# A change to a kernel

A Trainium2 kernel in raw Bass. Each change is traced through the code before it is run; then its result is given, and at the end why.

## The inputs

From the reference program:

~~~python
kernel_name = 'mk_gnn_resnorm_d2_gnn_r32_fd75a5'
~~~

The reference program's inputs, by name, type and shape:

~~~text
x: float32 [3125, 256]
src: int32 [53125]
dst: int32 [53125]
edge_type_200: int32 [53125]
L0_gnn_rel_emb: float32 [200, 256]
L0_gnn_weight_neighbor: float32 [256, 256]
L0_gnn_a: float32 [768, 1]
L0_gnn_W3: float32 [768, 768]
L0_gnn_loop_weight: float32 [256, 256]
L0_gnn_evolve_loop_weight: float32 [256, 256]
L1_gnn_W_self: float32 [256, 256]
L1_gnn_W_neigh: float32 [256, 256]
~~~

## The kernel

This version passes the check below. Parts that the changes do not touch are left out, as marked.

~~~python
from contextlib import ExitStack
import concourse.bass as bass
from concourse import mybir
def gnn_two_layers(nc, x, src, dst, etype, rel_emb, w_neighbor, a, w3, loop_w, evolve_w, w_self, w_neigh, out):
    f32, i32, bf16 = mybir.dt.float32, mybir.dt.int32, mybir.dt.bfloat16
    ALU, ACT, AX = mybir.AluOpType, mybir.ActivationFunctionType, mybir.AxisListType
    RMAX = bass.bass_isa.ReduceOp.max
    P = 128
    N, D = x.shape
    E = src.shape[0]
    R = rel_emb.shape[0]
    KD = D // P
    NT = -(-N // P)
    TAIL = N - (NT - 1) * P
    NPAD = NT * P
    EFULL = E // P
    EREM = E - EFULL * P
    GT = 8
    SLOTS = 4
    NG = -(-(EFULL + 1) // (GT * SLOTS)) * SLOTS
    ITERS = NG // SLOTS
    NE = NG * GT
    LOOK = 2
    RC = 4
    RP = NE // RC
    STAGES = NG + LOOK
    ROW0 = 272
    NACC = N + P
    TOPK = 32
    EPS = 1e-5
    LOWEST = -3.4028234663852886e38
    MAXPASS = NT
    X0 = 4
    score_bank = (0, 1, 2, 4, 5, 6, 0)
    LT = max(NT, 2 * ITERS)
    SC = 512
    table0 = nc.dram_tensor("table0", (NPAD, ROW0), f32).ap()
    table1 = nc.dram_tensor("table1", (NPAD, D), f32).ap()
    ctx = ExitStack()
    with ctx:
        def sb(name, shape, dt=f32):
            return ctx.enter_context(nc.sbuf_tensor(name, shape, dt))
        def sem(name):
            return ctx.enter_context(nc.semaphore(name))
# ... lines 45 to 51 left out
        sums = sb("sums", [P, 4, NACC])
        dst_score = sb("dst_score", [P, NACC])
        rel_score = sb("rel_score", [P, R])
        rows = sb("rows", [P, SLOTS, GT, ROW0])
# ... lines 56 to 98 left out
        def in_rows(*shape):
            n = 1
            for d in shape:
                n *= d
            at = flat_used[0]
            flat_used[0] += n
            assert flat_used[0] <= SLOTS * GT * ROW0
            names = "abcd"[:len(shape)]
            return rows_flat[:, at:at + n].rearrange(f"p ({' '.join(names)}) -> p {' '.join(names)}",
                                                     **dict(zip(names, shape)))
# ... lines 109 to 131 left out
        ps = [ctx.enter_context(nc.psum_tensor(f"ps{b}", [P, 512], f32)) for b in range(8)]
# ... lines 133 to 143 left out
        s_w3a = sem("s_w3a")
        s_dscore = sem("s_dscore")
        s_dscore_sb = sem("s_dscore_sb")
        s_w = sem("s_w")
        s_w_plus = sem("s_w_plus")
# ... lines 149 to 157 left out
        s_relp = sem("s_relp")
        s_setup = sem("s_setup")
        s_xs = sem("s_xs")
        s_xt = sem("s_xt")
# ... lines 162 to 193 left out
        class Layer:
            def __init__(self, tag):
                self.base = sem(f"base_ready{tag}")
                self.staged = sem(f"staged{tag}")
                self.allowed = sem(f"allowed{tag}")
# ... lines 199 to 210 left out
                self.summed = sem(f"summed{tag}")
                self.added = sem(f"added{tag}")
        L0, L1 = Layer("0"), Layer("1")
        def over_tiles(eng, step, head=4):
            loops = (NT - 3 - head) // 4
            for T in range(head):
                step(T, T % 2, T // 2, T % 4, T // 4)
            with eng.Fori(0, loops) as it:
                for h in range(head, head + 4):
                    step(eng.snap(it * 4 + h), h % 2, it * 2 + h // 2, h % 4, it + h // 4)
            for T in range(head + 4 * loops, NT):
                step(T, T % 2, T // 2, T % 4, T // 4)
        def known(T, test):
            return isinstance(T, int) and test(T)
        def free_of(eng, done, T):
            if not known(T, lambda t: t < 2):
                eng.wait_ge(done, T - 1)
        def tile_cols(T):
            return bass.ds(T * P, P)
# ... lines 230 to 243 left out
            def load_more(k):
                if k < 6 - KD:
                    sp.dma_start(w3_rest[:, k, :], w3_rows[:, KD + k, :]).then_inc(s_w3, 16)
                elif k == 6 - KD:
                    sp.dma_start(rel_sb[:, 0, :], rel_emb[0:P, :]).then_inc(s_rel, 16)
                    sp.dma_start(rel_sb[0:R - P, 1, :], rel_emb[P:R, :]).then_inc(s_rel, 16)
                elif k == 7 - KD:
                    sp.dma_start(w_loops[:, :, 0:D], loop_w.rearrange("(c p) f -> p c f", p=P)).then_inc(s_w, 16)
                    sp.dma_start(w_loops[:, :, D:2 * D], evolve_w.rearrange("(c p) f -> p c f", p=P)).then_inc(s_w, 16)
                elif k == 8 - KD:
                    sp.dma_start(w_l1[:, :, 0:D], w_self.rearrange("(c p) f -> p c f", p=P)).then_inc(s_w, 16)
                    sp.dma_start(w_l1[:, :, D:2 * D], w_neigh.rearrange("(c p) f -> p c f", p=P)).then_inc(s_w, 16)
            def store_table0(T, u, before, f, before4):
                sp.wait_ge(s_tab_sb, T + 1)
                sp.dma_start(table0[tile_cols(T), :], tab_out[:, f, :]).then_inc(s_t0[f], 16)
                if isinstance(T, int):
                    load_more(T)
            over_tiles(sp, store_table0, head=2 * X0)
            def store_table1(T, u, before, f, before4):
                sp.wait_ge(s_sparse, T + 1)
                sp.dma_start(table1[tile_cols(T), :], sparse[:, f, :]).then_inc(s_t1[f], 16)
            over_tiles(sp, store_table1)
            def store_out(T, u, before, f, before4):
                sp.wait_ge(s_fout, T + 1)
                if known(T, lambda t: t == NT - 1):
                    sp.dma_start(out[(NT - 1) * P:N, :], outs[0:TAIL, f, :]).then_inc(s_out[f], 16)
                else:
                    sp.dma_start(out[tile_cols(T), :], outs[:, f, :]).then_inc(s_out[f], 16)
# ... lines 272 to 275 left out
        def _(pool):
            for k, pad in enumerate((N, 0, 0)):
                pool.memset(edge_rows[:, k, RC - 1, :], pad).then_inc(s_pads, 1)
            pool.memset(rel_sb, 0.0).then_inc(s_pads, 1)
            pool.memset(x_sb[:, NT - 1:LT, :], 0.0).then_inc(s_pads, 1)
            pool.memset(ident[:], 0.0).then_inc(s_ident, 1)
            pool.iota(iota_i, pattern=[[1, 256]], base=0, channel_multiplier=0).then_inc(s_ones, 1)
            pool.wait_ge(s_ident, 1)
            pool.affine_select(out=ident[:], in_=ident[:], compare_op=ALU.not_equal, fill=1.0, base=0,
                               pattern=[[-1, P]], channel_multiplier=1).then_inc(s_ident, 1)
            pool.memset(dst_score[:, NPAD:NACC], 0.0).then_inc(s_zero, 1)
            pool.memset(sums[:], 0.0).then_inc(s_zero, 1)
            if LT > NT:
                pool.memset(xT[:, :, NPAD:LT * P], 0.0).then_inc(s_zero, 1)
            pool.wait_ge(s_span, 1)
            pool.partition_all_reduce(span[:].rearrange("p a g -> p (a g)"),
# ... lines 292 to 309 left out
            def gather(L, table, width):
                with pool.Fori(0, n_pass) as p:
                    with pool.Fori(0, ITERS) as it:
                        for s in range(SLOTS):
                            g = it * SLOTS + s
                            if L is L0 and s == 2:
                                pool.wait_ge(s_setup, 1)
                            pool.wait_ge(L.staged, p * STAGES + g + 1)
                            pool.wait_ge(L.summed, p * NG + g + 1)
                            pool.sem_inc(L.allowed, 1)
                            for k in range(GT):
                                pool.indirect_dma_start(
                                    out=rows[:, s, k, 0:width], out_offset=None, in_=table,
                                    in_offset=bass.IndirectOffsetOnAxis(ap=idx_slot[s][:, k:k + 1], axis=0),
                                ).then_inc(L.gathered[s], 16)
            for f in range(4):
                pool.wait_ge(s_t0[f], 16 * len(range(f, NT, 4)))
            gather(L0, table0, ROW0)
            def join(T, u):
                pool.wait_ge(s_parts, T + 1)
                pool.tensor_tensor(yb[:, u, 0, :], yb[:, u, 0, :], yb[:, u, 1, :], ALU.add).then_inc(s_half, 1)
                pool.wait_ge(s_half, T + 1)
                pool.tensor_tensor(yb[:, u, 3, :], yb[:, u, 0, :], yb[:, u, 2, :], ALU.add).then_inc(s_joined, 1)
            def middle(T, u, before, f, before4):
                if not known(T, lambda t: t + 2 >= NT):
                    join(T + 2, u)
            join(0, 0)
            join(1, 1)
            over_tiles(pool, middle)
            pool.wait_ge(s_acc, NT)
            pool.memset(sums[:, 0:KD, :], 0.0).then_inc(s_rezero, 1)
            for f in range(4):
                pool.wait_ge(s_t1[f], 16 * len(range(f, NT, 4)))
            gather(L1, table1, D)
        @block.scalar
        def _(act):
            def first_copy_in(T, u):
                if known(T, lambda t: t == X0):
                    act.wait_ge(s_x[3], 16)
                if known(T, lambda t: t == 2 * X0):
                    act.wait_ge(s_x[1], 16 * ((NT - 1 - 2 * X0) // 2))
                    act.wait_ge(s_x[2], 16)
                free_of(act, s_xt, T)
                nc.scalar.copy(xs[:, u, :], x_sb[:, bass.ds(T, 1), :].rearrange("p t f -> p (t f)")
                               ).then_inc(s_xs, 1)
            def first_transposed(T, u):
                act.wait_ge(s_xt, T + 1)
                free_of(act, s_tab_ps, T)
                free_of(act, s_xT, T)
                nc.scalar.copy(xTs[:, u, :, :].rearrange("p c n -> p (c n)"), ps[6 + u][:, 0:D]).then_inc(s_xTs, 1)
            def first(T, u, before, f, before4):
                if not known(T, lambda t: t + 1 >= NT):
                    first_transposed(T + 1, 1 - u)
                if known(T, lambda t: t == 2 * X0 - 2):
                    first_copy_in(2 * X0, 0)
                if not known(T, lambda t: t + 3 == 2 * X0 or t + 3 >= NT):
                    first_copy_in(T + 3, 1 - u)
            act.wait_ge(s_eps, 1)
            nc.scalar.activation(eps_t[:], ones[:, 0:1], ACT.Identity, scale=EPS)
            act.wait_ge(s_pads, 3)
            for k, e in enumerate((dst, src, etype)):
                whole = (RC - 1) * RP * P
                act.dma_start(edge_rows[:, k, 0:RC - 1, :],
                              e[0:whole].rearrange("(c r i) -> r c i", c=RC - 1, i=P)).then_inc(s_edges, 16)
                more = EFULL - (RC - 1) * RP
                act.dma_start(edge_rows[0:more, k, RC - 1, :],
                              e[whole:EFULL * P].rearrange("(r i) -> r i", i=P)).then_inc(s_edges, 16)
                act.dma_start(edge_rows[more:more + 1, k, RC - 1, 0:EREM],
                              e[EFULL * P:E].rearrange("(r i) -> r i", r=1)).then_inc(s_edges, 16)
            act.wait_ge(s_x[0], 16)
            first_copy_in(0, 0)
            first_copy_in(1, 1)
            first_transposed(0, 0)
            first_copy_in(2, 0)
            over_tiles(act, first, head=2 * X0)
            def stage(L, s, g):
                nc.scalar.copy(idx_slot[s][:], idx_tab[:, bass.ds(g * GT, GT)])
                nc.scalar.copy(tab_slot[:, s, :, :], tabs[:, :, bass.ds(g * GT, GT)]).then_inc(L.staged, 1)
            def stage_first(L, p):
                act.wait_ge(L.base, p + 1)
                for g in range(LOOK):
                    stage(L, g, g)
            act.wait_ge(s_passes, 1)
            n_pass = act.value_load(passes_i[0:1, 0:1], min_val=1, max_val=MAXPASS)
            stage_first(L0, 0)
            act.wait_ge(s_dscore, 1)
            for b in range(3):
                nc.scalar.copy(dst_score[:, b * SC:(b + 1) * SC], ps[score_bank[b]][:, :])
            act.drain()
            act.sem_inc(s_dscore_sb, 1)
            act.wait_ge(s_dscore, 2)
            for b in range(3, 5):
                nc.scalar.copy(dst_score[:, b * SC:(b + 1) * SC], ps[score_bank[b]][:, :])
            act.drain()
            act.sem_inc(s_dscore_sb, 1)
            def loop_in(T):
                nc.scalar.copy(loop_xT, xT[:, :, tile_cols(T)]).then_inc(s_loop_in, 1)
            def loop_out(T):
                act.wait_ge(s_loop_ps, T + 1)
                nc.scalar.copy(x_sb[:, bass.ds(T, 1), :].rearrange("p t f -> p (t f)"), ps[2][:, 0:D])
                nc.scalar.copy(xT[:, :, tile_cols(T)], ps[2][:, D:2 * D].rearrange("p (c n) -> p c n", c=KD))
            def edge_pass(p, messages):
                with act.Fori(0, ITERS) as it:
                    for s in range(SLOTS):
                        g = it * SLOTS + s
                        act.wait_ge(L0.score, p * NG + g + 1)
                        nc.scalar.activation(sc[:, s % 2, 2, :], sc[:, s % 2, 1, :], ACT.Exp).then_inc(L0.alpha, 1)
                        act.wait_ge(L0.summed, p * NG + g + SLOTS - 1)
                        stage(L0, (s + LOOK) % SLOTS, g + LOOK)
                        act.wait_ge(L0.staged, p * STAGES + g + 1)
                        for k in range(GT):
                            nc.scalar.activation(hot_rel[:, s % 2, k, 0:R], iota[:, 0:R], ACT.Abs,
                                                 bias=tab_slot[:, s, 2, k:k + 1])
                        act.drain()
                        nc.scalar.activation(hot_rel[:, s % 2, :, 0:R], hot_rel[:, s % 2, :, 0:R], ACT.Relu,
                                             bias=ones[:, 0:1], scale=-1.0).then_inc(L0.hot_rel, 1)
                        if messages and s % 2 == 0:
                            loop_in(it * 2 + s // 2)
                        act.wait_ge(L0.hot_dst, p * NG + g + 1)
                        nc.scalar.copy(hot_dst_b[:, s % 2, :, :], hot_dst[:, s % 2, :, :]).then_inc(L0.hot_dst_b, 1)
                        if messages and s % 2 == 1:
                            loop_out(it * 2 + s // 2)
                stage_first(L0, p + 1)
            act.wait_ge(s_dscore, 3)
            edge_pass(0, True)
            with act.If(n_pass > 1):
                with act.Fori(1, n_pass) as p:
                    edge_pass(p, False)
            act.end_ifs()
            def copy_sums(T, u):
                free_of(act, s_agg, T)
                nc.scalar.copy(acc_s[:, u, :, :], sums[:, :, tile_cols(T)]).then_inc(s_acc, 1)
            def parts(T, u):
                act.wait_ge(s_mask, T + 1)
                nc.scalar.activation(yb[:, u, 0, :], x_sb[:, bass.ds(T, 1), :].rearrange("p t f -> p (t f)"),
                                     ACT.Identity, scale=has_edges[:, u, 0:1])
                nc.scalar.activation(yb[:, u, 1, :].rearrange("p (c n) -> p c n", c=KD), xT[:, :, tile_cols(T)],
                                     ACT.Identity, scale=has_edges[:, u, 1:2])
                nc.scalar.activation(yb[:, u, 2, :], ps[0 + u][:, 0:D], ACT.Relu).then_inc(s_parts, 1)
            def deviation(T, u):
                act.wait_ge(s_var, T + 1)
                nc.scalar.activation(col[:, u, 0:1], mv[:, u, 1:2], ACT.Sqrt, bias=eps_t[:]).then_inc(s_std, 1)
            def neighbours_out(T, u, f):
                act.wait_ge(s_l1, T + 1)
                if not known(T, lambda t: t < 4):
                    act.wait_ge(s_sparse, T - 3)
                nc.scalar.copy(hn[:, f, :], ps[6 + u][:, D:2 * D]).then_inc(s_hn, 1)
            def residual_out(T, u):
                nc.scalar.copy(x_sb[:, bass.ds(T, 1), :].rearrange("p t f -> p (t f)"), ps[6 + u][:, 0:D]
                               ).then_inc(s_res, 1)
            def middle(T, u, before, f, before4):
                act.wait_ge(s_rstd, T + 1)
                nc.scalar.activation(x1s[:, u, :], yb[:, u, 3, :], ACT.Identity, bias=col[:, u, 2:3],
                                     scale=col[:, u, 1:2]).then_inc(s_x1, 1)
                act.wait_ge(s_x1t, T + 1)
                free_of(act, s_l1, T)
                nc.scalar.copy(x1Ts[:, u, :], ps[4 + u][:, 0:D]).then_inc(s_x1T, 1)
                if not known(T, lambda t: t + 2 >= NT):
                    parts(T + 2, u)
                if not known(T, lambda t: t + 1 >= NT):
                    deviation(T + 1, 1 - u)
                if not known(T, lambda t: t == 0):
                    neighbours_out(T - 1, 1 - u, (f - 1) % 4)
                    residual_out(T - 1, 1 - u)
                if not known(T, lambda t: t + 4 >= NT):
                    copy_sums(T + 4, u)
            nc.scalar.activation(root[:], ones[:, 0:1], ACT.Sqrt)
            act.wait_ge(L0.added, n_pass * (NG + 1) + 1)
            for T in range(2):
                copy_sums(T, T)
            for T in range(2):
                parts(T, T)
                copy_sums(T + 2, T)
            deviation(0, 0)
            stage_first(L1, 0)
            over_tiles(act, middle, head=5)
            neighbours_out(NT - 1, (NT - 1) % 2, (NT - 1) % 4)
            residual_out(NT - 1, (NT - 1) % 2)
            with act.Fori(0, n_pass) as p:
                with act.Fori(0, ITERS) as it:
                    for s in range(SLOTS):
                        g = it * SLOTS + s
                        act.wait_ge(L1.summed, p * NG + g + SLOTS - 1)
                        stage(L1, (s + LOOK) % SLOTS, g + LOOK)
                stage_first(L1, p + 1)
            def copy_last(T, f):
                if not known(T, lambda t: t < 4):
                    act.wait_ge(s_fagg, T - 3)
                nc.scalar.copy(acc_last[:, f, :, :], sums[:, 0:KD, tile_cols(T)]).then_inc(s_facc, 1)
            def write_out(T, u, f, before4):
                act.wait_ge(s_frstd, T + 1)
                if not known(T, lambda t: t < 4):
                    act.wait_ge(s_out[f], 16 * before4)
                nc.scalar.activation(outs[:, f, :], last_rows_sb[:, f, :], ACT.Identity, bias=col[:, u, 2:3],
                                     scale=col[:, u, 1:2]).then_inc(s_fout, 1)
            def last(T, u, before, f, before4):
                if not known(T, lambda t: t + 3 >= NT):
                    copy_last(T + 3, (f + 3) % 4)
                act.wait_ge(s_fvar, T + 1)
                nc.scalar.activation(col[:, u, 0:1], mv[:, u, 1:2], ACT.Sqrt, bias=eps_t[:]).then_inc(s_fstd, 1)
                if not known(T, lambda t: t == 0):
                    write_out(T - 1, 1 - u, (f - 1) % 4, before4 - (f == 0))
            act.wait_ge(L1.added, n_pass * (NG + 1) + 1)
            for T in range(3):
                copy_last(T, T)
            over_tiles(act, last)
            write_out(NT - 1, (NT - 1) % 2, (NT - 1) % 4, (NT - 1) // 4)
        @block.tensor
        def _(pe):
            pe.sem_inc(L0.summed, SLOTS)
            pe.sem_inc(L1.summed, SLOTS)
            def transpose_edges():
                pe.wait_ge(s_edge_f, 1)
                for k in range(3):
                    for c in range(RC):
                        last = nc.tensor.transpose(ps[3 + k][:, c * RP:(c + 1) * RP], edge_f[:, k, c, :],
                                                   ident[0:RP, 0:RP])
                last.then_inc(s_edge_t, 1)
            def transpose_x(T, u):
                pe.wait_ge(s_xs, T + 1)
                free_of(pe, s_xTs, T)
                for c in range(KD):
                    last = nc.tensor.transpose(ps[6 + u][:, c * P:(c + 1) * P], xs[:, u, c * P:(c + 1) * P], ident[:])
                last.then_inc(s_xt, 1)
            def first(T, u, before, f, before4):
                early = not known(T, lambda t: 2 * X0 - 2 <= t < 2 * X0)
                if early and not known(T, lambda t: t + 2 >= NT):
                    transpose_x(T + 2, u)
                pe.wait_ge(s_xTs, T + 1)
                free_of(pe, s_tab_sb, T)
                for c in range(KD):
                    last = nc.tensor.matmul(ps[0 + u][:, 0:D + 1], xTs[:, u, c, :], w_tab[:, c, :],
                                            start=(c == 0), stop=(c == KD - 1))
                last.then_inc(s_tab_ps, 1)
                if known(T, lambda t: t == 5):
                    transpose_edges()
                if not early:
                    transpose_x(T + 2, u)
            pe.wait_ge(s_ident, 2)
            transpose_x(0, 0)
            transpose_x(1, 1)
            pe.wait_ge(s_wn, 16)
            pe.wait_ge(s_wsrc, 1)
            over_tiles(pe, first, head=2 * X0)
            pe.wait_ge(s_xT, NT)
            pe.wait_ge(s_rel, 32)
            for r in range(2):
                for c in range(KD):
                    last = nc.tensor.transpose(ps[7][:, (2 * c + r) * P:(2 * c + r + 1) * P],
                                               rel_sb[:, r, c * P:(c + 1) * P], ident[:])
            last.then_inc(s_relT, 1)
            pe.wait_ge(s_wvec, 1)
            pe.wait_ge(s_tab_sb, NT)
            pe.wait_ge(s_span, 1)
            def dst_scores(blocks):
                for b in blocks:
                    n = min(NPAD, (b + 1) * SC) - b * SC
                    for c in range(KD):
                        last = nc.tensor.matmul(ps[score_bank[b]][:, 0:n], wd_bc[:, c, :],
                                                xT[:, c, b * SC:b * SC + n], start=(c == 0), stop=(c == KD - 1))
                last.then_inc(s_dscore, 1)
            dst_scores(range(3))
            pe.wait_ge(s_relT_sb, 1)
            for c in range(KD):
                nc.tensor.matmul(ps[7][:, 0:R], wr_bc[:, c, :], relT[:, c, 0:R],
                                 start=(c == 0), stop=(c == KD - 1))
            for r in range(2):
                for c in range(KD):
                    last = nc.tensor.matmul(ps[3][:, r * D:(r + 1) * D], relT[:, c, r * P:(r + 1) * P],
                                            w_tab[:, c, 0:D], start=(c == 0), stop=(c == KD - 1))
            last.then_inc(s_relp, 1)
            dst_scores(range(3, 5))
            pe.wait_ge(s_dscore_sb, 1)
            dst_scores(range(5, 7))
            pe.wait_ge(s_setup, 2)
            pe.wait_ge(s_passes, 1)
            n_pass = pe.value_load(passes_i[0:1, 0:1], min_val=1, max_val=MAXPASS)
            def loop_messages(T):
                pe.wait_ge(s_loop_in, T + 1)
                for c in range(KD):
                    last = nc.tensor.matmul(ps[2][:, :], loop_xT[:, c, :], w_loops[:, c, :],
                                            start=(c == 0), stop=(c == KD - 1))
                last.then_inc(s_loop_ps, 1)
            def edge_pass(p, messages):
                with pe.Fori(0, ITERS) as it:
                    for s in range(SLOTS):
                        g = it * SLOTS + s
                        if messages and s % 2 == 1:
                            loop_messages(it * 2 + s // 2)
                        pe.wait_ge(L0.added, p * (NG + 1) + g + 1)
                        pe.wait_ge(L0.hot_dst, p * NG + g + 1)
                        for q in range(KD):
                            for k in range(GT):
                                nc.tensor.matmul(ps[s % 2][:, q * P:(q + 1) * P], rows[:, s, k, q * P:(q + 1) * P],
                                                 hot_dst[:, s % 2, k, :], start=(k == 0), stop=(k == GT - 1))
                        pe.wait_ge(L0.hot_rel, p * NG + g + 1)
                        pe.wait_ge(L0.hot_dst_b, p * NG + g + 1)
                        for r in range(2):
                            for k in range(GT):
                                last = nc.tensor.matmul(ps[s % 2][:, (KD + r) * P:(KD + r + 1) * P],
                                                        hot_rel[:, s % 2, k, r * P:(r + 1) * P],
                                                        hot_dst_b[:, s % 2, k, :], start=(k == 0), stop=(k == GT - 1))
                        last.then_inc(L0.summed, 1)
            pe.wait_ge(s_w_plus, 1)
            edge_pass(0, True)
            with pe.If(n_pass > 1):
                with pe.Fori(1, n_pass) as p:
                    edge_pass(p, False)
            pe.end_ifs()
            def node_products(T, u):
                pe.wait_ge(s_acc, T + 1)
                if not known(T, lambda t: t < 2):
                    pe.wait_ge(s_parts, T - 1)
                for r in range(2):
                    nc.tensor.matmul(ps[0 + u][:, 0:D + 1], acc_s[:, u, KD + r, :], rel_tab[:, r, :],
                                     start=(r == 0), stop=False)
                for c in range(KD):
                    last = nc.tensor.matmul(ps[0 + u][:, c * P:(c + 1) * P], acc_s[:, u, c, :], ident[:],
                                            start=False, stop=(c == KD - 1))
                last.then_inc(s_agg, 1)
            def middle(T, u, before, f, before4):
                pe.wait_ge(s_x1, T + 1)
                free_of(pe, s_x1T, T)
                for c in range(KD):
                    last = nc.tensor.transpose(ps[4 + u][:, c * P:(c + 1) * P], x1s[:, u, c * P:(c + 1) * P], ident[:])
                last.then_inc(s_x1t, 1)
                if not known(T, lambda t: t + 3 >= NT):
                    node_products(T + 3, 1 - u)
                pe.wait_ge(s_x1T, T + 1)
                free_of(pe, s_res, T)
                for c in range(KD):
                    last = nc.tensor.matmul(ps[6 + u][:, :], x1Ts[:, u, c * P:(c + 1) * P], w_l1[:, c, :],
                                            start=(c == 0), stop=(c == KD - 1))
                last.then_inc(s_l1, 1)
            node_products(0, 0)
            node_products(1, 1)
            node_products(2, 0)
            over_tiles(pe, middle)
            pe.wait_ge(s_parts, NT)
            with pe.Fori(0, n_pass) as p:
                with pe.Fori(0, ITERS) as it:
                    for s in range(SLOTS):
                        g = it * SLOTS + s
                        pe.wait_ge(L1.added, p * (NG + 1) + g + 1)
                        pe.wait_ge(L1.hot_dst, p * NG + g + 1)
                        pe.wait_ge(L1.gathered[s], (p * ITERS + it + 1) * GT * 16)
                        for q in range(KD):
                            for k in range(GT):
                                last = nc.tensor.matmul(ps[s % 2][:, q * P:(q + 1) * P],
                                                        rows[:, s, k, q * P:(q + 1) * P], hot_dst[:, s % 2, k, :],
                                                        start=(k == 0), stop=(k == GT - 1))
                        last.then_inc(L1.summed, 1)
            def last_rows(T, u, before, f, before4):
                pe.wait_ge(s_facc, T + 1)
                if not known(T, lambda t: t < 3):
                    pe.wait_ge(s_fvar, T - 2)
                for c in range(KD):
                    last = nc.tensor.transpose(ps[4 + f][:, c * P:(c + 1) * P], acc_last[:, f, c, :], ident[:])
                last.then_inc(s_fagg, 1)
            over_tiles(pe, last_rows)
        @block.vector
        def _(dve):
            V = nc.vector
            def settle():
                dve.drain()
            V.memset(ones[:], 1.0).then_inc(s_eps, 1)
            V.memset(tab_out[:], 0.0)
# ... lines 677 to 682 left out
            V.memset(tabs[:], 0.0)
            V.memset(idx_tab[:], 0)
            V.memset(base_i[:], 0)
            dve.wait_ge(s_ones, 1)
            V.tensor_copy(iota[:], iota_i)
            def edge_floats():
                dve.wait_ge(s_edges, 9 * 16)
                V.tensor_copy(edge_f[:, :, :, :].rearrange("r k c i -> r k (c i)"),
                              edge_rows[:, :, :, :].rearrange("r k c i -> r k (c i)")).then_inc(s_edge_f, 1)
            def edge_tables():
                dve.wait_ge(s_edge_t, 1)
                V.tensor_copy(dst_f[:], ps[3][:, 0:NE])
                V.tensor_copy(idx_tab[:, 0:NE], ps[4][:, 0:NE])
                V.tensor_copy(tabs[:, 1, 0:NE], ps[5][:, 0:NE])
            def edge_spans():
                settle()
                V.tensor_scalar(tabs[:, 2, 0:NE], tabs[:, 1, 0:NE], -1.0, None, ALU.mult)
                V.memset(hot_rel[:, :, :, R:256], 0.0)
                V.tensor_reduce(span_in[:, 1, :], dst_f[:].rearrange("p (g k) -> p g k", k=GT), AX.X, ALU.max)
                V.tensor_reduce(base_cur[:], dst_f[:].rearrange("p (g k) -> p g k", k=GT), AX.X, ALU.min)
                settle()
                V.tensor_scalar(span_in[:, 0, :], base_cur[:], -1.0, None, ALU.mult).then_inc(s_span, 1)
            def count_passes():
                dve.wait_ge(s_spanned, 1)
                V.tensor_tensor(base_cur[:], span[:, 0, :], span[:, 1, :], ALU.add)
                settle()
                V.reduce_max(flags[:, 0:1], base_cur[:], AX.X)
                settle()
                V.tensor_scalar(flags[:, 1:2], flags[:, 0:1], float(P), None, ALU.is_ge)
                V.tensor_scalar(flags[:, 2:3], flags[:, 0:1], float(P), None, ALU.is_lt)
                settle()
                V.tensor_scalar(passes_i[:], flags[:, 1:2], float(MAXPASS - 1), 1.0, ALU.mult, ALU.add)
                V.tensor_scalar(base0[:], span[:, 0, :], flags[:, 2:3], -1.0, ALU.mult, ALU.mult)
                settle()
                V.sem_inc(s_passes, 1)
            def set_windows(L):
                V.tensor_copy(base_i[:, 1:1 + NG], base_cur[:])
                V.tensor_tensor(tabs[:, 0, 0:NE].rearrange("p (g k) -> p g k", k=GT),
                                dst_f[:].rearrange("p (g k) -> p g k", k=GT),
                                base_cur[:].unsqueeze(2).broadcast_to([P, NG, GT]), ALU.subtract)
                settle()
                dve.sem_inc(L.base, 1)
            def begin_layer(L):
                V.tensor_copy(base_cur[:], base0[:])
                settle()
                set_windows(L)
            def first(T, u, before, f, before4):
                dve.wait_ge(s_xTs, T + 1)
                V.tensor_copy(xT[:, :, tile_cols(T)], xTs[:, u, :, :]).then_inc(s_xT, 1)
                dve.wait_ge(s_tab_ps, T + 1)
                if not known(T, lambda t: t < 4):
                    dve.wait_ge(s_t0[f], before4 * 16)
                V.tensor_copy(tab_out[:, f, 0:D + 1], ps[0 + u][:, 0:D + 1]).then_inc(s_tab_sb, 1)
                if known(T, lambda t: t == 4):
                    edge_floats()
                if known(T, lambda t: t == 6):
                    edge_tables()
                if known(T, lambda t: t == 7):
                    edge_spans()
                if known(T, lambda t: t == NT - 5):
                    count_passes()
                    begin_layer(L0)
            over_tiles(dve, first, head=2 * X0)
            dve.wait_ge(s_w3a, 3)
            V.tensor_reduce(w_vec[:, KD:6], w3_rest[:, :, 0:3 * D // 4], AX.X, ALU.add)
            settle()
            for c in range(KD):
                V.tensor_scalar(wd_bc[:, c, :], ones[:], w_vec[:, 2 + c:3 + c], None, ALU.mult)
                last = V.tensor_scalar(wr_bc[:, c, :], ones[:], w_vec[:, 4 + c:5 + c], None, ALU.mult)
            last.then_inc(s_wvec, 1)
            dve.wait_ge(s_relT, 1)
            V.tensor_copy(relT.rearrange("p c r -> p (c r)"), ps[7][:, :]).then_inc(s_relT_sb, 1)
            dve.wait_ge(s_relp, 1)
            V.tensor_copy(rel_score[:], ps[7][:, 0:R])
            V.memset(rel_tab[:, :, D:D + 1], 1.0)
            V.tensor_copy(rel_tab[:, :, 0:D], ps[3][:, :].rearrange("p (r f) -> p r f", r=2)).then_inc(s_setup, 1)
            dve.wait_ge(s_dscore, 3)
            for b in range(5, 7):
                n = min(NPAD, (b + 1) * SC) - b * SC
                last = V.tensor_copy(dst_score[:, b * SC:b * SC + n], ps[score_bank[b]][:, 0:n])
            last.then_inc(s_setup, 1)
            dve.wait_ge(s_dscore_sb, 2)
            for f in range(4):
                dve.wait_ge(s_t0[f], 16 * len(range(f, NT, 4)))
            dve.wait_ge(s_zero, 2)
            dve.sem_inc(L0.added, 1)
            dve.sem_inc(L1.added, 1)
            n_pass = dve.value_load(passes_i[0:1, 0:1], min_val=1, max_val=MAXPASS)
            def window_before(g):
                return dve.value_load(base_i[0:1, bass.ds(g, 1)], min_val=0, max_val=N)
            def add_window(L, p, g, s, width, base):
                dve.wait_ge(L.added, p * (NG + 1) + g + 1)
                dve.wait_ge(L.summed, p * NG + g + SLOTS)
                win = sums[:, 0:width, bass.ds(base, P)]
                V.tensor_tensor(win, win, ps[(s + 1) % 2][:, 0:width * P].rearrange("p (q n) -> p q n", n=P),
                                ALU.add).then_inc(L.added, 1)
            def end_pass(L, p):
                dve.wait_ge(L.staged, (p + 1) * STAGES)
                V.tensor_scalar(base_cur[:], base_cur[:], float(P), None, ALU.add)
                settle()
                set_windows(L)
            def window_base(g):
                return dve.value_load(base_i[0:1, bass.ds(g + 1, 1)], min_val=0, max_val=N)
            def look_up(base, b, s, k, which):
                if which == "dst":
                    return V.scalar_tensor_tensor(out=products_d[:, k, :], in0=iota[:, 0:P],
                                                  scalar=tab_slot[:, s, 0, k:k + 1],
                                                  in1=dst_score[:, bass.ds(base, P)], op0=ALU.is_equal,
                                                  op1=ALU.mult, accum_out=score_dst[:, b, k:k + 1])
                return V.scalar_tensor_tensor(out=products_r[:, k, :], in0=iota[:, 0:R],
                                              scalar=tab_slot[:, s, 1, k:k + 1], in1=rel_score[:],
                                              op0=ALU.is_equal, op1=ALU.mult, accum_out=score_rel[:, b, k:k + 1])
            with dve.Fori(0, n_pass) as p:
                dve.wait_ge(L0.added, p * (NG + 1) + 1)
                V.memset(ps[1][:, :], 0.0)
                settle()
                base = window_base(0)
                dve.wait_ge(L0.staged, p * STAGES + 1)
                for which in ("dst", "rel"):
                    for k in range(GT):
                        last = look_up(base, 0, 0, k, which)
                last.then_inc(L0.looked_up, 1)
                with dve.Fori(0, ITERS) as it:
                    for s in range(SLOTS):
                        g = it * SLOTS + s
                        b, b1, s1 = s % 2, (s + 1) % 2, (s + 1) % SLOTS
                        base = window_base(g + 1)
                        nth = dve.snap(p * NG + g + 1)
                        looked = dve.snap(p * (NG + 1) + g + 1)
                        dve.wait_ge(L0.staged, p * STAGES + g + 2)
                        dve.wait_ge(L0.looked_up, looked)
                        look_up(base, b1, s1, 0, "dst")
                        V.tensor_tensor(sc[:, b, 0, :], score_dst[:, b, :], score_rel[:, b, :],
                                        ALU.add).then_inc(L0.joined, 1)
                        look_up(base, b1, s1, 1, "dst")
                        dve.wait_ge(L0.gathered[s], (p * ITERS + it + 1) * GT * 16)
                        dve.wait_ge(L0.joined, nth)
                        V.tensor_tensor(sc[:, b, 0, :], sc[:, b, 0, :], rows[:, s, :, D], ALU.add).then_inc(L0.scored, 1)
                        look_up(base, b1, s1, 2, "dst")
                        dve.wait_ge(L0.scored, nth)
                        V.scalar_tensor_tensor(out=sc[:, b, 1, :], in0=sc[:, b, 0, :], scalar=0.01,
                                               in1=sc[:, b, 0, :], op0=ALU.mult, op1=ALU.max).then_inc(L0.score, 1)
                        for k in (3, 4):
                            look_up(base, b1, s1, k, "dst")
                        dve.wait_ge(L0.alpha, nth)
                        V.tensor_scalar(sc[:, b, 3, :], sc[:, b, 2, :], 0.25, None, ALU.mult).then_inc(L0.quarter, 1)
                        look_up(base, b1, s1, 5, "dst")
                        dve.wait_ge(L0.quarter, nth)
                        V.reciprocal(sc[:, b, 4, :], sc[:, b, 3, :]).then_inc(L0.inverse, 1)
                        look_up(base, b1, s1, 6, "dst")
                        dve.wait_ge(L0.inverse, nth)
                        V.tensor_tensor(sc[:, b, 5, :], sc[:, b, 3, :], sc[:, b, 4, :], ALU.mult).then_inc(L0.weight, 1)
                        look_up(base, b1, s1, 7, "dst")
                        dve.wait_ge(L0.summed, p * NG + g + SLOTS - 1)
                        dve.wait_ge(L0.weight, nth)
                        for k in range(GT):
                            last = V.tensor_scalar(hot_dst[:, b, k, :], iota[:, 0:P], tab_slot[:, s, 0, k:k + 1],
                                                   sc[:, b, 5, k:k + 1], ALU.is_equal, ALU.mult)
                        last.then_inc(L0.hot_dst, 1)
                        for k in range(GT):
                            last = look_up(base, b1, s1, k, "rel")
                        last.then_inc(L0.looked_up, 1)
                        add_window(L0, p, g, s, 4, window_before(g))
                last_base = window_before(NG)
                end_pass(L0, p)
                add_window(L0, p, NG, NG, 4, last_base)
            def write_sparse(T, f, before4=None):
                if known(T, lambda t: t >= 4):
                    dve.wait_ge(s_t1[f], T // 4 * 16)
                elif not isinstance(T, int):
                    dve.wait_ge(s_t1[(f - 1) % 4], before4 * 16)
                V.scalar_tensor_tensor(out=sparse[:, f, :], in0=work[:, f, :], scalar=LOWEST, in1=hn[:, f, :],
                                       op0=ALU.is_equal, op1=ALU.mult).then_inc(s_sparse, 1)
            def counts(T, u):
                dve.wait_ge(s_agg, T + 1)
                V.tensor_scalar(has_edges[:, u, 0:1], ps[0 + u][:, D:D + 1], 0.0, None, ALU.is_gt)
                V.tensor_scalar(has_edges[:, u, 1:2], ps[0 + u][:, D:D + 1], 0.0, None, ALU.is_le)
                V.tensor_scalar(degree[:, bass.ds(T, 1)], ps[0 + u][:, D:D + 1], 1.0, None,
                                ALU.max).then_inc(s_mask, 1)
            def statistics(T, u):
                dve.wait_ge(s_joined, T + 1)
                V.bn_stats(bn[:, u, :], yb[:, u, 3, :])
            def inverse_std(T, u):
                dve.wait_ge(s_std, T + 1)
                V.reciprocal(col[:, u, 1:2], col[:, u, 0:1])
            def mean_over_std(T, u):
                V.tensor_scalar(col[:, u, 2:3], mv[:, u, 0:1], col[:, u, 1:2], -1.0, ALU.mult,
                                ALU.mult).then_inc(s_rstd, 1)
            def middle(T, u, before, f, before4):
                v = 1 - u
                stats = not known(T, lambda t: t + 1 >= NT)
                rounds = [r for r in reversed(range(TOPK // 8)) if not known(T, lambda t: not 0 <= t - 1 - r < NT)]
                def slot_source(r):
                    slot = (f - 1 - r) % 4
                    return slot, hn[:, slot, :] if r == 0 else work[:, slot, :]
                def find(r):
                    slot, source = slot_source(r)
                    V.max(top8[:, slot, :], source)
# ... lines 881 to 922 left out
            with dve.Fori(0, n_pass) as p:
                dve.wait_ge(L1.added, p * (NG + 1) + 1)
                V.memset(ps[1][:, :], 0.0)
                settle()
# ... lines 927 to 938 left out
            def scale_of(T, u):
                V.tensor_scalar(col[:, u, 2:3], mv[:, u, 0:1], col[:, u, 1:2], -1.0, ALU.mult,
                                ALU.mult).then_inc(s_frstd, 1)
            def add_mean(T, f):
                dve.wait_ge(s_fagg, T + 1)
                if not known(T, lambda t: t < 4):
                    dve.wait_ge(s_fout, T - 3)
                V.scalar_tensor_tensor(out=last_rows_sb[:, f, :], in0=ps[4 + f][:, 0:D], scalar=r_deg[:, bass.ds(T, 1)],
                                       in1=x_sb[:, bass.ds(T, 1), :].rearrange("p t f -> p (t f)"),
                                       op0=ALU.mult, op1=ALU.add)
            def last(T, u, before, f, before4):
                V.bn_stats(bn[:, u, :], last_rows_sb[:, f, :])
                if not known(T, lambda t: t + 1 >= NT):
                    add_mean(T + 1, (f + 1) % 4)
                if not known(T, lambda t: t == 0):
                    dve.wait_ge(s_fstd, T)
                    V.reciprocal(col[:, 1 - u, 1:2], col[:, 1 - u, 0:1])
                settle()
                V.bn_aggr(mv[:, u, :], bn[:, u, :]).then_inc(s_fvar, 1)
                if not known(T, lambda t: t == 0):
                    scale_of(T - 1, 1 - u)
# ... lines 960 to 966 left out
_INS = ["x", "src", "dst", "edge_type_200", "L0_gnn_rel_emb", "L0_gnn_weight_neighbor", "L0_gnn_a", "L0_gnn_W3",
        "L0_gnn_loop_weight", "L0_gnn_evolve_loop_weight", "L1_gnn_W_self", "L1_gnn_W_neigh"]
def kernel(**inputs):
# ... lines 970 to 975 left out
    for name in _INS:
        arr = _np.ascontiguousarray(inputs[name])
        arrays[f"in_{name}_dram"] = arr
        args.append(nc.dram_tensor(f"in_{name}_dram", arr.shape, _mybir.dt.from_np(arr.dtype),
                                   kind="ExternalInput").ap())
    args.append(nc.dram_tensor("out_0_dram", tuple(inputs["x"].shape), _mybir.dt.float32,
# ... lines 982 to 986 left out
~~~

## The check

Each version is built for the chip and then run in the instruction-level simulator with its race detector on. The run must end, and the outputs must be finite and agree with the reference within bounds. A version can fail by a data race, a semaphore race, a deadlock, NaN or inf, wrong values, a read of memory that it has not written, or a refusal by the build. The simulator fills memory that was never written with NaN and refuses most reads of bytes that still belong to an earlier tile.

## Change 1, to the kernel above

~~~diff
--- before.py
+++ after.py
@@ -392,16 +392,13 @@
             act.wait_ge(s_passes, 1)
             n_pass = act.value_load(passes_i[0:1, 0:1], min_val=1, max_val=MAXPASS)
             stage_first(L0, 0)
-            act.wait_ge(s_dscore, 1)
-            for b in range(3):
-                nc.scalar.copy(dst_score[:, b * SC:(b + 1) * SC], ps[score_bank[b]][:, :])
-            act.drain()
-            act.sem_inc(s_dscore_sb, 1)
-            act.wait_ge(s_dscore, 2)
-            for b in range(3, 5):
-                nc.scalar.copy(dst_score[:, b * SC:(b + 1) * SC], ps[score_bank[b]][:, :])
-            act.drain()
-            act.sem_inc(s_dscore_sb, 1)
+            for nth, blocks in enumerate((range(3), range(3, 5), range(5, 7))):
+                act.wait_ge(s_dscore, nth + 1)
+                for b in blocks:
+                    n = min(NPAD, (b + 1) * SC) - b * SC
+                    nc.scalar.copy(dst_score[:, b * SC:b * SC + n], ps[score_bank[b]][:, 0:n])
+                act.drain()
+                act.sem_inc(s_dscore_sb, 1)
             def loop_in(T):
                 nc.scalar.copy(loop_xT, xT[:, :, tile_cols(T)]).then_inc(s_loop_in, 1)
             def loop_out(T):
@@ -430,7 +427,6 @@
                         if messages and s % 2 == 1:
                             loop_out(it * 2 + s // 2)
                 stage_first(L0, p + 1)
-            act.wait_ge(s_dscore, 3)
             edge_pass(0, True)
             with act.If(n_pass > 1):
                 with act.Fori(1, n_pass) as p:
@@ -581,7 +577,8 @@
             dst_scores(range(3, 5))
             pe.wait_ge(s_dscore_sb, 1)
             dst_scores(range(5, 7))
-            pe.wait_ge(s_setup, 2)
+            pe.wait_ge(s_setup, 1)
+            pe.wait_ge(s_dscore_sb, 3)
             pe.wait_ge(s_passes, 1)
             n_pass = pe.value_load(passes_i[0:1, 0:1], min_val=1, max_val=MAXPASS)
             def loop_messages(T):
@@ -756,12 +753,6 @@
             V.tensor_copy(rel_score[:], ps[7][:, 0:R])
             V.memset(rel_tab[:, :, D:D + 1], 1.0)
             V.tensor_copy(rel_tab[:, :, 0:D], ps[3][:, :].rearrange("p (r f) -> p r f", r=2)).then_inc(s_setup, 1)
-            dve.wait_ge(s_dscore, 3)
-            for b in range(5, 7):
-                n = min(NPAD, (b + 1) * SC) - b * SC
-                last = V.tensor_copy(dst_score[:, b * SC:b * SC + n], ps[score_bank[b]][:, 0:n])
-            last.then_inc(s_setup, 1)
-            dve.wait_ge(s_dscore_sb, 2)
             for f in range(4):
                 dve.wait_ge(s_t0[f], 16 * len(range(f, NT, 4)))
             dve.wait_ge(s_zero, 2)
@@ -798,9 +789,11 @@
                 settle()
                 base = window_base(0)
                 dve.wait_ge(L0.staged, p * STAGES + 1)
-                for which in ("dst", "rel"):
-                    for k in range(GT):
-                        last = look_up(base, 0, 0, k, which)
+                for k in range(GT):
+                    look_up(base, 0, 0, k, "rel")
+                dve.wait_ge(s_dscore_sb, 3)
+                for k in range(GT):
+                    last = look_up(base, 0, 0, k, "dst")
                 last.then_inc(L0.looked_up, 1)
                 with dve.Fori(0, ITERS) as it:
                     for s in range(SLOTS):
~~~

### Trace

1. The diff, in order.
 - ACT: the two copy groups become a loop over range(3), range(3, 5), range(5, 7). It waits `s_dscore` 1, 2, 3, copies banks 0,1,2 / 4,5 / 6,0 into `dst_score`, drains, and increments `s_dscore_sb` each time.
 - ACT: `act.wait_ge(s_dscore, 3)` before `edge_pass(0, True)` goes.
 - PE: `s_setup` 2 becomes `s_setup` 1 plus `s_dscore_sb` 3.
 - DVE: the copies of blocks 5 and 6, their `s_setup` increment, and the waits `s_dscore` 3 and `s_dscore_sb` 2 go.
 - DVE: the first look-ups run "rel" first, then wait `s_dscore_sb` 3, then "dst"; `looked_up` rides on the last "dst".

2. Hunk 1, extents. `n = min(NPAD, (b + 1) * SC) - b * SC`. For b = 0 this is columns 0:512 from bank 0; for b = 4, columns 2048:2560 from bank 5, if NPAD reaches that far. For b = 6 the start is 3072 and n = NPAD - 3072 when NPAD is at most 3584. PE writes `ps[score_bank[b]][:, 0:n]` with the same formula, so every copied byte has been written. ScalarE may read PSUM and write SBUF in fp32, so the operands are legal. The destination tail NPAD:NACC is Pool's memset under `s_zero` and is disjoint.

3. Hunk 1, bank 0 used twice. Could block 6 overwrite block 0 before it is copied? PE has `pe.wait_ge(s_dscore_sb, 1)` before `dst_scores(range(5, 7))`, and ACT increments it after copying banks 0 to 2 and draining. Bank 0 is then rewritten, and ACT reads it at `s_dscore` 3. This pair is ordered by those two waits.

4. Progress. PE increments `s_dscore` after blocks 0-2, then 3-4 (after `s_relT_sb`, `s_relp`), then waits `s_dscore_sb` 1, then increments a third time. ACT reaches `s_dscore_sb` 1, 2, 3 with waits 1, 2, 3 on `s_dscore`. Nothing ACT waits on in that loop needs PE's later wait for 3. PE's `s_setup` 1 comes from DVE's `rel_tab` copy after `s_relp`. DVE's wait for `s_dscore_sb` 3 needs only ACT and those PE blocks. There is no cycle.

5. Hunk 2. ACT's removed wait for `s_dscore` 3 is now inside the loop at nth = 2, before `edge_pass`. The first ACT access in `edge_pass` to a bank is `loop_out` on ps[2], after `s_loop_ps`. The wait survives under another line.

6. Hunk 3. PE's edge matmuls write ps[0] and ps[1], and `loop_messages` writes ps[2]. ACT's reads of these banks are finished at `s_dscore_sb` 3, because each increment follows a drain. DVE's reads of ps[7] and ps[3] precede `s_setup` 1 on an in-order queue, and that increment is on the last read. `pool.wait_ge(s_setup, 1)` needs 1 only, so Pool still passes. No other printed wait needs `s_setup` 2.

7. Hunk 5, data. `look_up(..., "rel")` reads `rel_score`, which DVE wrote earlier, with `settle()` between, so the same-engine read after write is drained. `tab_slot` is covered by `L0.staged`. The "dst" look-ups read `dst_score` after `s_dscore_sb` 3, which covers all seven ACT blocks. `looked_up` on the last "dst" comes after the "rel" ones in DVE's strict FIFO, and the loop waits on it before reading `score_dst` and `score_rel`. In the loop, `look_up(base, b1, s1, 0, "dst")` lies after the wait too. The counts are 1 before the loop and NG in it, as before.

8. Hunk 4, the waits that left with the block. The old `dve.wait_ge(s_dscore_sb, 2)` stood before `dve.sem_inc(L0.added, 1)` and so before the pass loop. Its group-1 part covered ACT's reads of banks 0, 1 and 2. DVE's next PSUM access is, at p = 0:
 `dve.wait_ge(L0.added, p * (NG + 1) + 1)`
 `V.memset(ps[1][:, :], 0.0)`
 `settle()`
 and only later `dve.wait_ge(L0.staged, ...)` and `dve.wait_ge(s_dscore_sb, 3)`. Bank 1 is `score_bank[1]`, holding block 1, which ACT reads with `nc.scalar.copy(dst_score[:, 512:1024], ps[1][:, 0:512])`. Does anything still put this ACT read before DVE's memset?

9. DVE's waits before the memset, each tested for a path from ACT's copy.
 - `s_relp` 1: PE increments it after blocks 0-2 and the relation products, before its `pe.wait_ge(s_dscore_sb, 1)`. It orders PE's write of bank 1 ahead of DVE, but not ACT's read.
 - `s_t0[f]`: DMAs issued by sync after `s_tab_sb`, which DVE itself increments. ACT's copies are not upstream.
 - `s_zero` 2: Pool's memsets of `dst_score` tail and `sums`, issued in its setup, before any wait on these scores.
 - `L0.added` 1: DVE's own `sem_inc`.
 - `s_w3a`, `s_wvec`, `s_relT`: all are before or beside the score matmuls.
 - `value_load(passes_i...)` reads DVE's own data.
 None depends on ACT having passed `s_dscore` 1.

10. The schedule that shows it. After PE's first `s_dscore` increment, ACT copies bank 0, then bank 1, then bank 2, each 512 columns. ACT may also be behind in `stage_first(L0, 0)`. Meanwhile PE goes on through `s_relT_sb`, six or so matmuls, and `s_relp`; DVE copies `rel_score`, memsets and copies `rel_tab`, finds `s_t0` and `s_zero` met or soon met, and writes zeros to all of ps[1]. The old wait for `s_dscore_sb` stopped it; the new wait for 3 stands after the memset. The read by ACT and the write by DVE of the same bytes of bank 1 are unordered on every schedule. The Trainium skill's PSUM page says that two engines on one bank and quadrant at once raise a collision, ScalarE and VectorE pairs included. If the memset came first, block 1 of `dst_score` would also be zeros.

11. Remaining places. DVE's memset against later PE writes of ps[1]: for g = 0, s % 2 = 0 uses ps[0], and the first ps[1] matmul at g = 1 needs `hot_dst` from DVE, later in DVE order. The removed wait has no other effect on `L0.added`: PE now holds its own wait for 3. Layer 1's memset of ps[1] is after all of this. Left-out lines lie in constructors and the layer-1 part; the DVE stretch from `s_relp` to the memset is printed in full.

12. Forecast. One fault is found: DVE's zeroing of bank 1 lost its order after ACT's copy out of bank 1. It is certain as a missing order, whatever the timing, and a race detector meets it at the first pass. Wrong scores would only follow from it. Deadlock, semaphore counts and operands all close. A data race is expected.

Verdict before the run: it fails with a data race (chance of passing: 5 in 100).

### Result

The version failed with a data race.

~~~text
PsumBankConflict: PSUM bank conflict (core 0): DVE WRITE(ps1) and the earlier Activation READ(ps1) both use PSUM bank 1, partitions 0-31, and nothing orders them: the earlier instruction is Activation instruction #66 and engine DVE is only synchronized with Activation instructions through #60.
Prior Instruction I-928 : ACT TensorCopy out=[dt.float32@dst_score_set+512:[[3253, 128], [1, 512]]] in=[dt.float32@ps1_set:[[512, 128], [1, 512]]] 
Current Instruction I-3099 : DVE Memset wait:S[added0]>=R[DVE_tmp_3096] out=[dt.float32@ps1_set:[[512, 128], [1, 512]]] mode=Const constant=0 
~~~

## Trying a fix

Steps 8 to 10 found this fault: I-3099 is DVE's `V.memset(ps[1][:, :], 0.0)`, and I-928 is ACT's copy of block 1 to `dst_score` from column 512. DVE is synchronized only through ACT #60; the copy is #66. Waiting for `s_dscore_sb` 1 before the memset restores the order.

~~~diff
--- before.py
+++ after.py
@@ -757,4 +757,5 @@
                 dve.wait_ge(s_t0[f], 16 * len(range(f, NT, 4)))
             dve.wait_ge(s_zero, 2)
+            dve.wait_ge(s_dscore_sb, 1)
             dve.sem_inc(L0.added, 1)
             dve.sem_inc(L1.added, 1)
~~~

The first count follows ACT's drain after banks 0 to 2, and bank 1 holds no later block. ACT reaches it from PE's first `s_dscore`, so no cycle forms, and counts 2 and 3 come later on ACT. The "rel" look-ups still precede the wait for 3. The remaining risk is a left-out alias of `products_r` or `score_rel`, or a left-out wait on `s_setup` 2; neither seems likely. Chance of passing: 85 in 100.

The patched version passed the check.

The run confirms that an order after ACT's first group of copies is enough to clear the conflict; the patched version was not run on a chip. The patch cures the fault and keeps what the change set out to do: the copies stay on ACT and the "rel" look-ups still precede the wait for 3, though they now follow the first count, as the memset before them must. The line could also stand directly before the memset. The forecast weighed left-out lines as a risk, and none stopped the run.

## Why change 1 failed

The rule, from the message and the Trainium skill's PSUM page, is that accesses by two engines to one bank and quadrant need an order. Before the change, `dve.wait_ge(s_dscore_sb, 2)` ahead of the pass loop supplied it, because ACT raised the first count only after `act.drain()`. The removed `dve.wait_ge(s_dscore, 3)` supplied it too, because PE raised that third count only after its own `pe.wait_ge(s_dscore_sb, 1)`.

The fault can show on a chip: the page measures ScalarE-read against VectorE-write collisions as errors with wrong data, and a memset that came first would leave zeros in block 1 of `dst_score`. The chip timing is not run.

The trace in hindsight. The forecast was right, by the true cause. Steps 8 and 9 decided it: the removed wait, then the search for any other path from ACT's copy. Step 10 names the pair that the message prints.

Step 9 is false in "DVE's waits before the memset" where it lists `s_wvec`: DVE increments it with `last.then_inc(s_wvec, 1)`, and `pe.wait_ge(s_wvec, 1)` waits. The list also leaves out earlier DVE waits such as `s_xTs`, which ACT raises before these copies; the finding stands. The source of `s_w3a` is not printed, so that item rested on left-out lines. Step 11 is false in "Left-out lines lie in constructors and the layer-1 part": lines of the sync, Pool and DVE set-up (230 to 243, 292 to 309, 677 to 682) are left out too; the DVE stretch from `s_relp` to the memset is printed, as it says.

The result settles that no unseen line orders the pair. The deadlock and count checks of steps 4 and 7 fit the pass of the patched version, which keeps those lines and adds one wait for the first count.

To carry over. When a block of copies moves from one engine to another and its wait goes with it, look for the first later access by the old engine to each PSUM bank whose accesses that wait covered (here bank 1, which the moved copies do not read), and check that a wait, direct or through a third engine, still orders it after the end of those accesses.
